# A change to a kernel

A Trainium2 kernel in raw Bass. Each change is traced through the code before it is run; then its result is given, and at the end why.

## The inputs

From the reference program:

~~~python
kernel_name = 'mk_gnn_resnorm_d1_gnn_r32_dfb0d1'
_drawn_inputs = setup_inputs
def setup_inputs(seed: int=0):
    np.random.seed(seed)
    _w = jnp.asarray
    def _rec_inputs():
        import jax
        import jax.numpy as jnp
        _gk = jax.random.key(seed)
        x = 0.0001712 + 1 * jax.random.normal(jax.random.fold_in(_gk, 1), (3125, 16), jnp.float32)
        src = jax.random.randint(jax.random.fold_in(_gk, 2), (100000,), 0, 3125, jnp.int32)
        dst = jax.random.randint(jax.random.fold_in(_gk, 3), (100000,), 0, 3125, jnp.int32)
        _o = jnp.argsort(dst, stable=True)
        src = src[_o]
        dst = dst[_o]
        edge_attr_6 = jax.random.uniform(jax.random.fold_in(_gk, 11), (100000, 6), jnp.float32, 0.0, 1)
        return (x, src, dst, edge_attr_6)
    x, src, dst, edge_attr_6 = _rec_inputs()
    def _L0_gnn_setup():
        import jax, jax.numpy as jnp
        import numpy as np
        LATENT = 16
        KDIM = 128
        EDIM = 6
        DEPTH = 4
        N_NODES = 50000
        N_EDGES = 25000
        def _kernel_net(edge_attr, kW1, kb1, kW2, kb2, kW3, kb3):
            h = jax.nn.gelu(edge_attr @ kW1 + kb1)
            h = jax.nn.gelu(h @ kW2 + kb2)
            return h @ kW3 + kb3
        key = jax.random.key(seed)
        ks = jax.random.split(key, 12)
        inp = {'nodes': jax.random.normal(ks[0], (N_NODES, LATENT), dtype=jnp.float32), 'edge_index': jax.random.randint(ks[1], (2, N_EDGES), 0, N_NODES, dtype=jnp.int64), 'edge_attr': jax.random.uniform(ks[2], (N_EDGES, EDIM), dtype=jnp.float32), 'kW1': jax.random.normal(ks[3], (EDIM, KDIM), dtype=jnp.float32) / np.sqrt(EDIM), 'kb1': jnp.zeros((KDIM,), dtype=jnp.float32), 'kW2': jax.random.normal(ks[4], (KDIM, KDIM), dtype=jnp.float32) / np.sqrt(KDIM), 'kb2': jnp.zeros((KDIM,), dtype=jnp.float32), 'kW3': jax.random.normal(ks[5], (KDIM, LATENT * LATENT), dtype=jnp.float32) / np.sqrt(KDIM), 'kb3': jnp.zeros((LATENT * LATENT,), dtype=jnp.float32), 'root_W': jax.random.normal(ks[6], (DEPTH, LATENT, LATENT), dtype=jnp.float32) / np.sqrt(LATENT), 'root_b': jnp.zeros((DEPTH, LATENT), dtype=jnp.float32)}
        return inp
    _L0_gnn_all = _L0_gnn_setup()
    _L0_gnn_in = {k: v for k, v in _L0_gnn_all.items() if k in ('kW1', 'kb1', 'kW2', 'kb2', 'kW3', 'kb3', 'root_W', 'root_b')}
    del _L0_gnn_all
    return {'x': x, 'src': src, 'dst': dst, 'edge_attr_6': edge_attr_6, 'L0_gnn_kW1': _L0_gnn_in['kW1'], 'L0_gnn_kb1': _L0_gnn_in['kb1'], 'L0_gnn_kW2': _L0_gnn_in['kW2'], 'L0_gnn_kb2': _L0_gnn_in['kb2'], 'L0_gnn_kW3': _L0_gnn_in['kW3'], 'L0_gnn_kb3': _L0_gnn_in['kb3'], 'L0_gnn_root_W': _L0_gnn_in['root_W'], 'L0_gnn_root_b': _L0_gnn_in['root_b']}
def setup_inputs(seed=0):
    import zlib
    import numpy as np
    out = dict(_drawn_inputs(seed))
    spreads = {'L0_gnn_kb1': (0.0, 0.443),
     'L0_gnn_kb2': (0.0, 0.1),
     'L0_gnn_kb3': (0.0, 0.1),
     'L0_gnn_root_b': (0.0, 0.1)}
    factors = {'edge_attr_6': 3.866}
    for name, (base, spread) in spreads.items():
        noise = np.random.default_rng([zlib.crc32(name.encode()), seed]).standard_normal(out[name].shape)
        drawn = base * np.exp(spread * noise) if base else spread * noise
        out[name] = jnp.asarray(drawn.astype(out[name].dtype))
    for name, factor in factors.items():
        out[name] = (out[name] * factor).astype(out[name].dtype)
    return out
~~~

## The kernel

This version passes the check below. Parts that the changes do not touch are left out, as marked.

~~~python
import concourse.bass as bass
from concourse import mybir
# ... lines 3 to 8 stand in the diff
ACT = mybir.ActivationFunctionType
AX = mybir.AxisListType
# ... lines 11 to 16 stand in the diff
    lo = -(-n_nodes // P)
# ... lines 18 to 29 stand in the diff
def at_least(eng, sem, value):
    if not isinstance(value, int) or value > 0:
        eng.wait_ge(sem, value)
def gnn_kernel(nc, x, src, dst, edge_attr, kW1, kb1, kW2, kb2, kW3, kb3, root_W, root_b, consts, out):
    N, LAT = x.shape
    E, ED = edge_attr.shape
    K = kW2.shape[0]
    DEPTH = root_W.shape[0]
    d = layout(N, E, LAT)
    LO, HI, NT, NG, RB = d["LO"], d["HI"], d["NT"], d["NG"], d["RB"]
    cols, ncols = constants(N, E, LAT)
    NW = -(-N // SL)
    FULL, REST = E // P, E % P
    NL = LO * LAT
    NLD = NL + LO
# ... lines 45 to 53 stand in the diff
        def sb(name, shape, dt=F32):
            return ctx.enter_context(nc.sbuf_tensor(name, shape, dt))
        def sem(name):
            return ctx.enter_context(nc.semaphore(name))
        cst = sb("cst", [P, ncols])
        ident = cst[:, cols["ident"][0]:cols["ident"][1]]
        slot_tile = cst[:, cols["slot_tile"][0]:cols["slot_tile"][1]]
        slot = cst[:, cols["slot"][0]:cols["slot"][1]]
        slots = cst[:, cols["slots"][0]:cols["slots"][1]]
# ... lines 63 to 73 stand in the diff
        rb = sb("rb", [P, DEPTH, LAT])
        rows_i = sb("rows_i", [P, 2, RB, P], I32)
        rows_f = sb("rows_f", [P, 2, RB, P])
# ... lines 77 to 80 left out
        wide_any = sb("wide_any", [P, 1])
        narrow = sb("narrow", [P, 1])
# ... lines 83 to 88 stand in the diff
        rel = sb("rel", [P, NT])
        picked = sb("picked", [P, NG, TG])
# ... lines 91 to 95 left out
        attrT = sb("attrT", [P, 4 * P])
        h1 = [sb(f"h1_{b}", [K, 4 * P]) for b in range(2)]
        h2T = [sb(f"h2T_{b}", [K, 4 * P]) for b in range(2)]
# ... lines 99 to 108 stand in the diff
        hot_lo = sb("hot_lo", [P, LO], BF16)
        spread = [sb(f"spread{b}", [P, 3, NLD], BF16) for b in range(2)]
# ... lines 111 to 121 left out
        bank = [ctx.enter_context(nc.psum_tensor(f"bank{i}", [P, 512], F32)) for i in range(8)]
        ps_g = bank[0:2]
# ... lines 124 to 135 stand in the diff
        attr_loaded = first_sem
        attr_turned = sem("attr_turned")
        attrT_ready = sem("attrT_ready")
        mm1_done = sem("mm1_done")
        h1_ready = sem("h1_ready")
        mm2_done = sem("mm2_done")
        h2T_ready = sem("h2T_ready")
        h2_turned = sem("h2_turned")
        h2_ready = sem("h2_ready")
        h2_stored = [sem("h2_stored0"), sem("h2_stored1")]
        h2_loaded = [sem("h2_loaded0"), sem("h2_loaded1")]
        ix_ready = sem("ix_ready")
        gathers_begun = sem("gathers_begun")
# ... lines 149 to 154 stand in the diff
        xsum_copied = sem("xsum_copied")
        slot_done = sem("slot_done")
        hot_ready = sem("hot_ready")
        split_step = sem("split_step")
        slot_read = sem("slot_read")
# ... lines 160 to 168 stand in the diff
                @block.gpsimd
                def _(pool):
                    pool.dma_reset()
                    for s in every:
                        pool.sem_clear(s)
        def setup():
            block = ctx2.enter_context(nc.Block())
            @block.sync
            def _(sp):
# ... lines 178 to 184 stand in the diff
                    sp.dma_start(w1[32 * j:32 * j + ED, :], kW1).then_inc(s_load, 16)
                x_rows = x.rearrange("(h l) f -> h (l f)", l=LO)
                sp.dma_start(x0[0:HI, :, :].rearrange("p l f -> p (l f)"), x_rows).then_inc(s_load, 16)
                sp.dma_start(xn[0:HI, :, :].rearrange("p l f -> p (l f)"), x_rows).then_inc(s_load, 16)
# ... lines 189 to 195 left out
                for w, a in enumerate((src, dst)):
                    whole = FULL // P
                    if whole:
                        sp.dma_start(rows_i[:, w, 0:whole, :],
                                     a[0:whole * P * P].rearrange("(g r e) -> r g e", r=P, e=P)).then_inc(s_rows, 16)
                    more = FULL - whole * P
                    if more:
                        sp.dma_start(rows_i[0:more, w, whole, :],
                                     a[whole * P * P:FULL * P].rearrange("(r e) -> r e", e=P)).then_inc(s_rows, 16)
# ... lines 205 to 211 stand in the diff
                pool.memset(root[:, :, :], 0.0).then_inc(s_fill, 1)
                pool.memset(rows_i[:, 0, :, :], 0).then_inc(s_fill, 1)
                pool.memset(rows_i[:, 1, :, :], int(NOWHERE)).then_inc(s_fill, 1)
                pool.memset(ones[:, :], 1.0).then_inc(s_fill, 1)
# ... lines 216 to 221 stand in the diff
                def link(ins):
# ... lines 223 to 231 stand in the diff
                link(nc.vector.tensor_reduce(most[:, :], real[:, :, :], AX.X, ALU.max))
                link(nc.vector.tensor_tensor(wide[:, :], most[:, :], least[:, :], ALU.subtract))
# ... lines 234 to 237 left out
                for r in range(RB):
                    n = min(P, NT - r * P)
                    at = slice(r * P, r * P + n)
# ... lines 241 to 255 stand in the diff
                    nc.tensor.matmul(bank[r % 2][:, 0:P], ones[:, :], diag[:, r, :], start=True, stop=True)
                    nc.tensor.transpose(bank[r % 2][:, P:2 * P], rows_f[:, 0, r, :], ident)
                    nc.tensor.transpose(bank[r % 2][:, 2 * P:3 * P], rows_f[:, 1, r, :], ident).then_inc(s_mm, 1)
                nc.tensor.matmul(bank[2][:, 0:1], ones[:, :], wide_any[:, :], start=True, stop=True).then_inc(s_mm, 1)
        def windows(new_base):
            with nc.Block() as block:
                @block.vector
                def _(dve):
                    done = [0]
                    def link(ins):
                        done[0] += 1
                        ins.then_inc(s_chain, 1)
                        dve.wait_ge(s_chain, done[0])
# ... lines 269 to 279 left out
                    link(nc.vector.tensor_reduce(node_hi[:, :], below[:, :, :], AX.X, ALU.add))
                    link(nc.vector.tensor_scalar(node_hi[:, :], node_hi[:, :], -1.0, None, ALU.add))
# ... lines 282 to 288 stand in the diff
                step(0, 0, 0)
                step(1, 1, 0)
# ... lines 291 to 297 stand in the diff
                    sp.wait_ge(h2_ready, 4 * (g + 1))
                    sp.dma_start(h2_dram[bass.ds(g * P, P), :], h2[b][:, :, :].rearrange("p t k -> p (t k)"))\
                      .then_inc(h2_stored[b], 16)
                def step(g, b, half):
                    if not with_mlp:
# ... lines 303 to 311 stand in the diff
                                         .rearrange("(t e) f -> e t f", e=P)).then_inc(attr_loaded[b], 16)
                        if REST:
                            sp.dma_start(attr[b][0:REST, t, 0:ED], edge_attr[FULL * P:E, :]).then_inc(attr_loaded[b], 16)
# ... lines 315 to 320 left out
                if with_mlp:
                    store(NG - 1, 0)
                    sp.wait_ge(h2_stored[0], 16 * (NG - NG // 2))
                    sp.wait_ge(h2_stored[1], 16 * (NG // 2))
            last_loads = 16 * (bool(FULL - (NG - 1) * TG) + bool(REST))
# ... lines 326 to 361 stand in the diff
                        nc.scalar.copy(g_sb[b][:, 4 * j:4 * j + 4, :, :].rearrange("k t s i -> k (t s i)"),
                                       ps_g[j % 2][:, :]).then_inc(g_copied, 1)
# ... lines 364 to 369 stand in the diff
                steps = 5
                def spread_slots(g, b):
# ... lines 372 to 390 left out
                    for s in range(3):
                        nc.vector.tensor_tensor(
                            spread[b][:, s, 0:NL].rearrange("p (l o) -> p l o", o=LAT),
                            hot_lo[:, :].unsqueeze(2).to_broadcast([P, LO, LAT]),
                            part[s][:, 0:LAT].unsqueeze(1).to_broadcast([P, LO, LAT]), ALU.mult)
# ... lines 396 to 425 stand in the diff
                            xs[b][:, t, :, :],
# ... lines 427 to 432 stand in the diff
                nc.vector.tensor_tensor(agg[0:HI, :], agg[0:HI, :], ps_agg[0:HI, 0:NLD], ALU.add)
# ... lines 434 to 445 stand in the diff
                    last.then_inc(attr_turned, 1)
                    pe.wait_ge(attrT_ready, g + 1)
                    for n in range(6):
# ... lines 449 to 459 left out
                        if n >= 2:
# ... lines 461 to 463 left out
                            for q in range(4):
                                last = nc.tensor.transpose(ps_t[:, P * q:P * (q + 1)],
                                                           h2T[m % 2][:, P * q:P * (q + 1)], ident)
                            last.then_inc(h2_turned, 1)
                def scatter(g, b):
                    pe.wait_ge(spread_ready, g + 1)
                    known = isinstance(g, int)
                    for s in range(3):
                        n = NLD if s == 0 else NL
                        last = nc.tensor.matmul(ps_agg[0:HI, 0:n], hot_hi[b][:, :], spread[b][:, s, 0:n],
# ... lines 474 to 484 stand in the diff
                        at_least(pe, g_copied, g * 4 + (j - 1))
                        for t in range(4):
                            last = nc.tensor.matmul(ps_g[j % 2][:, P * t:P * (t + 1)], h2[b][:, 4 * j + t, :],
                                                    xs[b][:, 4 * j + t, :, :].rearrange("p s i -> p (s i)"),
# ... lines 489 to 502 stand in the diff
                        nc.tensor.matmul(ps_slot, g_sb[b][:, :, :, i].rearrange("k t s -> k (t s)"), w3[:, LAT * i:LAT * (i + 1)],
# ... lines 504 to 513 stand in the diff
                def _(dve):
                    done = [0]
                    def link(ins):
                        done[0] += 1
                        ins.then_inc(s_chain, 1)
                        dve.wait_ge(s_chain, done[0])
# ... lines 520 to 532 left out
                    dve.wait_ge(s_mm, 2 * NCB)
                    link(nc.vector.tensor_tensor(pre[0:HI, :, :], pre[0:HI, :, :],
                                                 bank[2][0:HI, 0:NL].rearrange("p (l o) -> p l o", o=LAT), ALU.add))
# ... lines 536 to 541 stand in the diff
                    for c in range(NCB):
                        n = min(CB, NL - c * CB)
                        if c >= 2:
                            pe.wait_ge(s_copied, c)
                        nc.tensor.transpose(bank[c % 2][0:n, 0:HI], xn_f[0:HI, c * CB:c * CB + n],
                                            ident[0:HI, 0:HI]).then_inc(s_mm, 1)
                    for c in range(NCB):
                        n = min(CB, NL - c * CB)
                        pe.wait_ge(s_copied, c + 2)
                        nc.tensor.matmul(bank[2][0:HI, c * CB:c * CB + n], xT[0:n, c, :], root_l[0:n, 0:n],
                                         start=True, stop=True).then_inc(s_mm, 1)
                @block.scalar
                def _(act):
                    act.wait_ge(s_chain, 6)
                    nc.scalar.activation(xn[0:HI, :, :], pre[0:HI, :, :], ACT.Gelu_apprx_tanh).then_inc(s_load, 1)
                @block.sync
                def _(sp):
                    sp.wait_ge(s_load, 1)
# ... lines 560 to 565 stand in the diff
                @block.vector
                def _(dve):
                    done = [0]
                    def link(ins):
                        done[0] += 1
                        ins.then_inc(s_chain, 1)
                        dve.wait_ge(s_chain, done[0])
                    y, m, v = pre[0:HI, :, :], mean[0:HI, :], var[0:HI, :]
                    wide3 = [HI, LO, LAT]
                    link(nc.vector.tensor_tensor(y, x0[0:HI, :, :], xn[0:HI, :, :], ALU.add))
                    link(nc.vector.tensor_reduce(m, y, AX.X, ALU.add))
                    link(nc.vector.tensor_scalar(m, m, 1.0 / LAT, None, ALU.mult))
                    link(nc.vector.tensor_tensor(y, y, m.unsqueeze(2).to_broadcast(wide3), ALU.subtract))
                    link(nc.vector.tensor_tensor(sq[0:HI, :, :], y, y, ALU.mult))
                    link(nc.vector.tensor_reduce(v, sq[0:HI, :, :], AX.X, ALU.add))
                    link(nc.vector.tensor_scalar(v, v, 1.0 / LAT, EPS, ALU.mult, ALU.add))
                    dve.wait_ge(s_mm, 1)
                    link(nc.vector.reciprocal(v, mean[0:HI, :]))
                    link(nc.vector.tensor_tensor(y, y, v.unsqueeze(2).to_broadcast(wide3), ALU.mult))
                @block.scalar
                def _(act):
                    act.wait_ge(s_chain, 7)
                    nc.scalar.activation(mean[0:HI, :], var[0:HI, :], ACT.Sqrt).then_inc(s_mm, 1)
                @block.sync
                def _(sp):
                    sp.wait_ge(s_chain, 9)
                    sp.dma_start(out.rearrange("(h l) f -> h (l f)", l=LO),
                                 pre[0:HI, :, :].rearrange("p l f -> p (l f)")).then_inc(s_rows, 16)
                    sp.wait_ge(s_rows, 16)
        ctx2 = ExitStack()
        with ctx2:
# ... lines 597 to 608 stand in the diff
        update(0)
# ... lines 610 to 616 left out
def constant_table(n_nodes, n_edges, lat):
    import numpy as np
    d = layout(n_nodes, n_edges, lat)
    cols, n = constants(n_nodes, n_edges, lat)
    p = np.arange(P)
    table = np.zeros((P, n), np.float32)
    for name, v in (("ident", np.eye(P)),
                    ("slot_tile", p[:, None] // SL == np.arange(TG)[None]),
                    ("slot", (p % SL)[:, None]),
# ... lines 626 to 632 stand in the diff
    import numpy as np
# ... lines 634 to 647 left out
~~~

## The check

Each version is built for the chip and then run in the instruction-level simulator with its race detector on. The run must end, and the outputs must be finite and agree with the reference within bounds. A version can fail by a data race, a semaphore race, a deadlock, NaN or inf, wrong values, a read of memory that it has not written, or a refusal by the build. The simulator fills memory that was never written with NaN and refuses most reads of bytes that still belong to an earlier tile. The race detector takes semaphore waits and drains, with what follows from them, as order. Queue order serves between TensorE's matmuls and transposes, except in the row-tile case below; on another engine it does not order a compute instruction's write after an earlier compute instruction's read, whatever the distance. It also counts as data races, when nothing orders them, two engines on one PSUM bank and 32-partition quadrant, reads included; two matmuls from different row tiles of one tiling mode into one bank and quadrant; and two Pool instructions in which different Q7 cores both read or both write the same 16 partitions, the cores being counted from each operand's start partition. A wait on an engine's compute instruction covers its earlier compute instructions. Most reads of SBUF or PSUM bytes last written under another tensor's name are refused, padding included.

## Change 1, to the kernel above

~~~diff
--- before.py
+++ after.py
@@ -3,6 +3,7 @@
 from contextlib import ExitStack
 F32 = mybir.dt.float32
 BF16 = mybir.dt.bfloat16
+F16 = mybir.dt.float16
 I32 = mybir.dt.int32
 U32 = mybir.dt.uint32
 ALU = mybir.AluOpType
@@ -11,6 +12,10 @@
 P = 128
 TG = 16
 SL = 8
+PART = 9
+NPICK = 6
+BANK_PICKS = 3
+MAGIC = 1.5 * 2 ** 23
 NOWHERE = 1.0e6
 EPS = 1e-5
 def layout(n_nodes, n_edges, lat):
@@ -18,12 +23,14 @@
     hi = n_nodes // lo
     assert hi * lo == n_nodes and (lat + 1) * lo <= 512
     tiles = -(-n_edges // (P * TG)) * TG
-    return dict(LO=lo, HI=hi, NT=tiles, NG=tiles // TG, RB=-(-tiles // P))
+    return dict(LO=lo, HI=hi, NT=tiles, NG=tiles // TG, RB=-(-tiles // P),
+                NC=-(-n_nodes // (PART * P)))
 def constants(n_nodes, n_edges, lat):
     d = layout(n_nodes, n_edges, lat)
     at, cols = 0, {}
     for name, n in (("ident", P), ("slot_tile", TG), ("slot", 1), ("slots", SL),
-                    ("first_of_hi", d["HI"]), ("his", d["HI"]), ("los", d["LO"])):
+                    ("first_of_hi", d["HI"]), ("his", d["HI"]), ("los", d["LO"]),
+                    ("parts", PART), ("chunk_hi", d["NC"])):
         cols[name] = (at, at + n)
         at += n
     return cols, at
@@ -45,9 +52,12 @@
     PER = TG * LAT
     CB = 8 * LAT
     NCB = -(-NL // CB)
-    PAIRS = (NG - 3) // 2
-    assert NG % 2 == 1 and NG >= 5 and K == P and TG * SL == P
+    NC = d["NC"]
+    PL = PART * LAT
+    PAIRS = (NG - 5) // 2
+    assert NG % 2 == 1 and NG >= 7 and K == P and TG * SL == P
     nodes_dram = nc.dram_tensor("nodes_scratch", (N, LAT), F32).ap()
+    part_dram = nc.dram_tensor("src_part_scratch", (NT, P), F16).ap()
     h2_dram = nc.dram_tensor("h2_scratch", (NG * P, TG * K), F32).ap()
     ctx = ExitStack()
     with ctx:
@@ -63,11 +73,14 @@
         first_of_hi = cst[:, cols["first_of_hi"][0]:cols["first_of_hi"][1]]
         his = cst[:, cols["his"][0]:cols["his"][1]]
         los = cst[:, cols["los"][0]:cols["los"][1]]
+        parts = cst[:, cols["parts"][0]:cols["parts"][1]]
+        chunk_hi = cst[:, cols["chunk_hi"][0]:cols["chunk_hi"][1]]
         ones = sb("ones", [P, P])
+        one_b = sb("one_b", [P, 1], BF16)
         w1 = sb("w1", [P, K])
         w2 = sb("w2", [K, K])
         w3 = sb("w3", [K, LAT * LAT])
-        b3 = sb("b3", [LAT, LAT])
+        b3 = sb("b3", [3 * LAT, LAT])
         b1 = sb("b1", [K, 1])
         b2 = sb("b2", [K, 1])
         root = sb("root", [P, DEPTH, P])
@@ -83,6 +96,11 @@
         flag = sb("flag", [P, 1], I32)
         diag = sb("diag", [P, RB, P])
         src_e = sb("src_e", [P, NT], U32)
+        src_f = sb("src_f", [P, NT])
+        src_hi = sb("src_hi", [P, NT])
+        src_part = sb("src_part", [P, NT])
+        row_hi = sb("row_hi", [P, RB, P])
+        row_hi16 = sb("row_hi16", [P, RB, P], F16)
         dst_e = sb("dst_e", [P, NT])
         base0 = sb("base0", [P, NT])
         base = sb("base", [P, NT])
@@ -99,10 +117,19 @@
         h2 = [sb(f"h2_{b}", [P, TG, K]) for b in range(2)]
         ix = [sb(f"ix{b}", [P, TG], U32) for b in range(2)]
         xe = [sb(f"xe{b}", [P, TG, LAT]) for b in range(2)]
-        in_slot = [sb(f"in_slot{b}", [P, TG, SL]) for b in range(2)]
+        in_slot = [sb(f"in_slot{b}", [P, TG, SL], BF16) for b in range(2)]
+        xp = [sb(f"xp{b}", [P, TG, 3, LAT], BF16) for b in range(2)]
+        x_left = sb("x_left", [P, 2, TG, LAT])
+        hi_all = [sb(f"hi_all{b}", [P, NPICK * P], F16) for b in range(2)]
+        hot_src = [sb(f"hot_src{b}", [P, NC, NPICK * P], BF16) for b in range(2)]
+        hot_part = [sb(f"hot_part{b}", [P, NPICK, PART], BF16) for b in range(2)]
+        masked = sb("masked", [P, NPICK, PART, LAT])
+        table_f = sb("table_f", [P, NC, PL])
+        table_left = sb("table_left", [P, NC, PL])
+        table = sb("table", [P, NC, 3, PL], BF16)
         xs = [sb(f"xs{b}", [P, TG, SL, LAT]) for b in range(2)]
         g_sb = [sb(f"g_sb{b}", [K, TG, SL, LAT]) for b in range(2)]
-        xsum = sb("xsum", [LAT, P])
+        xsum = sb("xsum", [3 * LAT, P])
         part = [sb(f"part{s}", [P, LAT + 1], BF16) for s in range(3)]
         left = [sb(f"left{s}", [P, LAT]) for s in range(2)]
         hot_hi = [sb(f"hot_hi{b}", [P, HI], BF16) for b in range(2)]
@@ -124,12 +151,15 @@
         ps_agg = bank[2]
         ps_slot = bank[3][:, 0:LAT]
         ps_deg = bank[3][:, LAT:LAT + 1]
-        ps_xsum = bank[4][0:LAT, 0:P]
+        ps_xsum = bank[4][0:3 * LAT, 0:P]
         ps_attr, ps_1, ps_2, ps_t = bank[4:8]
+        ps_pick = bank[5:7]
         s_chain = sem("s_chain")
         s_load = sem("s_load")
         s_fill = sem("s_fill")
         s_rows = sem("s_rows")
+        s_hi = sem("s_hi")
+        s_hi_out = sem("s_hi_out")
         s_mm = sem("s_mm")
         s_copied = sem("s_copied")
         first_sem = [sem("attr_loaded0"), sem("attr_loaded1")]
@@ -149,6 +179,12 @@
         gathered = [sem("gathered0"), sem("gathered1")]
         in_slot_ready = sem("in_slot_ready")
         xs_ready = sem("xs_ready")
+        x_split = sem("x_split")
+        hi_loaded = [sem("hi_loaded0"), sem("hi_loaded1")]
+        hot_src_ready = sem("hot_src_ready")
+        picked_done = sem("picked_done")
+        masked_ready = sem("masked_ready")
+        selected = sem("selected")
         g_done = sem("g_done")
         g_copied = sem("g_copied")
         xsum_done = sem("xsum_done")
@@ -160,9 +196,10 @@
         spread_ready = sem("spread_ready")
         scattered = sem("scattered")
         agg_ready = sem("agg_ready")
-        every = [s_chain, s_load, s_fill, s_rows, s_mm, s_copied, *attr_loaded, attr_turned, attrT_ready,
+        every = [s_chain, s_load, s_fill, s_rows, s_hi, s_hi_out, s_mm, s_copied, *attr_loaded, attr_turned, attrT_ready,
                  mm1_done, h1_ready, mm2_done, h2T_ready, h2_turned, h2_ready, *h2_stored, *h2_loaded,
-                 ix_ready, gathers_begun, *gathered, in_slot_ready, xs_ready, g_done, g_copied, xsum_done, xsum_copied,
+                 ix_ready, gathers_begun, *gathered, in_slot_ready, xs_ready, x_split, *hi_loaded,
+                 hot_src_ready, picked_done, masked_ready, selected, g_done, g_copied, xsum_done, xsum_copied,
                  slot_done, hot_ready, split_step, slot_read, spread_ready, scattered, agg_ready]
         def clear_counts():
             with nc.Block() as block:
@@ -178,7 +215,8 @@
                 sp.dma_start(cst[:, :], consts).then_inc(s_load, 16)
                 sp.dma_start(w2[:, :], kW2).then_inc(s_load, 16)
                 sp.dma_start(w3[:, :], kW3).then_inc(s_load, 16)
-                sp.dma_start(b3[:, :], kb3.rearrange("(i o) -> i o", i=LAT)).then_inc(s_load, 16)
+                for s in range(3):
+                    sp.dma_start(b3[LAT * s:LAT * (s + 1), :], kb3.rearrange("(i o) -> i o", i=LAT)).then_inc(s_load, 16)
                 sp.dma_start(b1[:, :], kb1.rearrange("(k a) -> k a", a=1)).then_inc(s_load, 16)
                 sp.dma_start(b2[:, :], kb2.rearrange("(k a) -> k a", a=1)).then_inc(s_load, 16)
                 for j in range(4):
@@ -205,7 +243,14 @@
                     if REST:
                         sp.dma_start(rows_i[more:more + 1, w, whole, 0:REST],
                                      a[FULL * P:E].rearrange("(r e) -> r e", r=1)).then_inc(s_rows, 16)
-                sp.wait_ge(s_load, 16 * 21)
+                sp.wait_ge(s_hi, 1)
+                whole, more = NT // P, NT % P
+                sp.dma_start(part_dram[0:whole * P, :].rearrange("(g r) e -> r g e", r=P),
+                             row_hi16[:, 0:whole, :]).then_inc(s_hi_out, 16) if whole else None
+                if more:
+                    sp.dma_start(part_dram[whole * P:NT, :], row_hi16[0:more, whole, :]).then_inc(s_hi_out, 16)
+                sp.wait_ge(s_load, 16 * 23)
+                sp.wait_ge(s_hi_out, 16 * (bool(whole) + bool(more)))
             n_rows = 16 * 2 * (bool(FULL // P) + bool(FULL % P) + bool(REST))
             @block.gpsimd
             def _(pool):
@@ -216,6 +261,8 @@
                 for b in range(2):
                     pool.memset(attr[b][:, :, :], 0.0)
                 pool.memset(agg[:, :], 0.0)
+                pool.memset(table_f[:, :, :], 0.0)
+                pool.memset(one_b[:, :], 1.0)
             @block.vector
             def _(dve):
                 done = [0]
@@ -223,9 +270,15 @@
                     done[0] += 1
                     ins.then_inc(s_chain, 1)
                     dve.wait_ge(s_chain, done[0])
-                dve.wait_ge(s_load, 16 * 21)
+                dve.wait_ge(s_load, 16 * 23)
                 dve.wait_ge(s_rows, n_rows)
                 link(nc.vector.tensor_copy(rows_f[:, :, :, :], rows_i[:, :, :, :]))
+                def divide(hi, of):
+                    link(nc.vector.tensor_scalar(hi, of, 1.0 / PART, -(PART - 1) / 2 / PART, ALU.mult, ALU.add))
+                    link(nc.vector.tensor_scalar(hi, hi, MAGIC, None, ALU.add))
+                    link(nc.vector.tensor_scalar(hi, hi, -MAGIC, None, ALU.add))
+                divide(row_hi[:, :, :], rows_f[:, 0, :, :])
+                nc.vector.tensor_copy(row_hi16[:, :, :], row_hi[:, :, :]).then_inc(s_hi, 1)
                 link(nc.vector.tensor_reduce(least[:, :], rows_f[:, 1, :, :], AX.X, ALU.min))
                 link(nc.vector.scalar_tensor_tensor(real[:, :, :], rows_f[:, 1, :, :], NOWHERE / 2,
                                                     rows_f[:, 1, :, :], ALU.is_lt, ALU.mult))
@@ -241,15 +294,19 @@
                     dve.wait_ge(s_mm, r + 1)
                     nc.vector.tensor_copy(base0[:, at], bank[r % 2][:, 0:n])
                     nc.vector.tensor_copy(src_e[:, at], bank[r % 2][:, P:P + n])
+                    nc.vector.tensor_copy(src_f[:, at], bank[r % 2][:, P:P + n])
                     nc.vector.tensor_copy(dst_e[:, at], bank[r % 2][:, 2 * P:2 * P + n]).then_inc(s_copied, 1)
                 dve.wait_ge(s_mm, RB + 1)
                 link(nc.vector.tensor_copy(flag[:, :], bank[2][:, 0:1]))
                 link(nc.vector.tensor_scalar(narrow[:, :], bank[2][:, 0:1], 0.5, None, ALU.is_lt))
-                nc.vector.tensor_scalar(base0[:, :], base0[:, :], narrow[:, :], None, ALU.mult)
+                link(nc.vector.tensor_scalar(base0[:, :], base0[:, :], narrow[:, :], None, ALU.mult))
+                divide(src_hi[:, :], src_f[:, :])
+                nc.vector.scalar_tensor_tensor(src_part[:, :], src_hi[:, :], -float(PART), src_f[:, :],
+                                               ALU.mult, ALU.add)
             @block.tensor
             def _(pe):
                 pe.wait_ge(s_fill, 4)
-                pe.wait_ge(s_chain, 7 + RB)
+                pe.wait_ge(s_chain, 10 + RB)
                 for r in range(RB):
                     if r >= 2:
                         pe.wait_ge(s_copied, r - 1)
@@ -282,7 +339,10 @@
                     link(nc.vector.scalar_tensor_tensor(node_lo[:, :], node_hi[:, :], -float(LO), node[:, :],
                                                         ALU.mult, ALU.add))
             clear_counts()
-        def edge_pass(table, with_mlp):
+        def edge_pass(rows, with_mlp):
+            n_pick = 0 if with_mlp else NPICK
+            n_banks = n_pick // BANK_PICKS
+            n_dma = TG - n_pick
             block_ctx = nc.Block()
             block = block_ctx.__enter__()
             def over_groups(eng, step):
@@ -291,7 +351,10 @@
                 with eng.Fori(1, 1 + PAIRS) as h:
                     step(h * 2, 0, h)
                     step(h * 2 + 1, 1, h)
-                step(NG - 1, 0, (NG - 1) // 2)
+                for g in range(NG - 3, NG):
+                    step(g, g % 2, g // 2)
+            def last_group(g):
+                return isinstance(g, int) and g == NG - 1
             @block.sync
             def _(sp):
                 def store(g, b):
@@ -303,9 +366,13 @@
                         at_least(sp, g_done, 4 * (g - 1))
                         sp.dma_start(h2[b][:, :, :].rearrange("p t k -> p (t k)"),
                                      h2_dram[bass.ds(g * P, P), :]).then_inc(h2_loaded[b], 16)
+                        at_least(sp, hot_src_ready, g - 1)
+                        sp.dma_start(hi_all[b][:, :], part_dram[bass.ds(g * TG + n_dma, n_pick), :]
+                                     .rearrange("t e -> (t e)").unsqueeze(0).to_broadcast([P, n_pick * P]))\
+                          .then_inc(hi_loaded[b], 16)
                         return
                     at_least(sp, attr_turned, g - 1)
-                    if isinstance(g, int) and g == NG - 1:
+                    if last_group(g):
                         t = FULL - g * TG
                         if t:
                             sp.dma_start(attr[b][:, 0:t, 0:ED], edge_attr[g * TG * P:FULL * P, :]
@@ -326,36 +393,38 @@
             @block.gpsimd
             def _(pool):
                 def step(g, b, half):
-                    at_least(pool, gathered[b], half * (16 * TG))
+                    at_least(pool, gathered[b], half * (16 * n_dma))
                     nc.gpsimd.tensor_copy(ix[b][:, :], src_e[:, bass.ds(g * TG, TG)]).then_inc(ix_ready, 1)
                     pool.wait_ge(ix_ready, g + 1)
                     at_least(pool, xs_ready, g - 1)
                     at_least(pool, xsum_done, g - 1)
                     pool.sem_inc(gathers_begun, 1)
-                    for t in range(TG):
-                        pool.indirect_dma_start(out=xe[b][:, t, :], out_offset=None, in_=table,
+                    for t in range(n_dma):
+                        pool.indirect_dma_start(out=xe[b][:, t, :], out_offset=None, in_=rows,
                                                 in_offset=bass.IndirectOffsetOnAxis(ap=ix[b][:, t:t + 1], axis=0))\
                             .then_inc(gathered[b], 16)
                 over_groups(pool, step)
-                pool.wait_ge(gathered[0], (NG - NG // 2) * 16 * TG)
-                pool.wait_ge(gathered[1], (NG // 2) * 16 * TG)
+                pool.wait_ge(gathered[0], (NG - NG // 2) * 16 * n_dma)
+                pool.wait_ge(gathered[1], (NG // 2) * 16 * n_dma)
             @block.scalar
             def _(act):
+                def mlp(g):
+                    for n in range(5):
+                        if n < 4:
+                            i = g * 4 + n
+                            act.wait_ge(mm1_done, i + 1)
+                            at_least(act, mm2_done, i - 1)
+                            nc.scalar.activation(h1[n % 2][:, :], ps_1[:, :], ACT.Gelu_apprx_tanh,
+                                                 bias=b1[:, :]).then_inc(h1_ready, 1)
+                        if n > 0:
+                            i, m = g * 4 + (n - 1), n - 1
+                            act.wait_ge(mm2_done, i + 1)
+                            at_least(act, h2_turned, i - 1)
+                            nc.scalar.activation(h2T[m % 2][:, :], ps_2[:, :], ACT.Gelu_apprx_tanh,
+                                                 bias=b2[:, :]).then_inc(h2T_ready, 1)
                 def step(g, b, half):
-                    if with_mlp:
-                        for n in range(5):
-                            if n < 4:
-                                i = g * 4 + n
-                                act.wait_ge(mm1_done, i + 1)
-                                at_least(act, mm2_done, i - 1)
-                                nc.scalar.activation(h1[n % 2][:, :], ps_1[:, :], ACT.Gelu_apprx_tanh,
-                                                     bias=b1[:, :]).then_inc(h1_ready, 1)
-                            if n > 0:
-                                i, m = g * 4 + (n - 1), n - 1
-                                act.wait_ge(mm2_done, i + 1)
-                                at_least(act, h2_turned, i - 1)
-                                nc.scalar.activation(h2T[m % 2][:, :], ps_2[:, :], ACT.Gelu_apprx_tanh,
-                                                     bias=b2[:, :]).then_inc(h2T_ready, 1)
+                    if with_mlp and not last_group(g):
+                        mlp(g + 1)
                     at_least(act, slot_done, g - 1)
                     for j in range(4):
                         act.wait_ge(g_done, g * 4 + (j + 1))
@@ -364,6 +433,8 @@
                     act.wait_ge(xsum_done, g + 1)
                     at_least(act, slot_done, g)
                     nc.scalar.copy(xsum[:, :], ps_xsum).then_inc(xsum_copied, 1)
+                if with_mlp:
+                    mlp(0)
                 over_groups(act, step)
             @block.vector
             def _(dve):
@@ -396,30 +467,57 @@
                     nc.vector.tensor_tensor(spread[b][:, 0, NL:NLD], hot_lo[:, :],
                                             part[0][:, LAT:LAT + 1].to_broadcast([P, LO]), ALU.mult)\
                         .then_inc(spread_ready, 1)
-                def step(g, b, half):
-                    first = isinstance(g, int) and g == 0
-                    if with_mlp:
-                        dve.wait_ge(attr_turned, g + 1)
-                        at_least(dve, mm1_done, g * 4)
-                        nc.vector.tensor_copy(attrT[:, :], ps_attr[:, :]).then_inc(attrT_ready, 1)
-                    if not first:
-                        spread_slots(g - 1, 1 - b)
-                    if with_mlp:
-                        at_least(dve, g_done, 4 * (g - 1))
-                        at_least(dve, h2_stored[b], half * 16)
-                        for j in range(4):
-                            dve.wait_ge(h2_turned, g * 4 + (j + 1))
-                            nc.vector.tensor_copy(
-                                h2[b][:, :, :].rearrange("p (q j) k -> p j q k", j=4)[:, j, :, :],
-                                ps_t[:, :].rearrange("p (q k) -> p q k", k=K)).then_inc(h2_ready, 1)
+                def mlp_copies(g, b, half):
+                    dve.wait_ge(attr_turned, g + 1)
+                    at_least(dve, mm1_done, g * 4)
+                    nc.vector.tensor_copy(attrT[:, :], ps_attr[:, :]).then_inc(attrT_ready, 1)
+                    at_least(dve, g_done, 4 * (g - 1))
+                    at_least(dve, h2_stored[b], half * 16)
+                    for j in range(4):
+                        dve.wait_ge(h2_turned, g * 4 + (j + 1))
+                        nc.vector.tensor_copy(
+                            h2[b][:, :, :].rearrange("p (q j) k -> p j q k", j=4)[:, j, :, :],
+                            ps_t[:, :].rearrange("p (q k) -> p q k", k=K)).then_inc(h2_ready, 1)
+                def hot_sources(g, b, half):
+                    at_least(dve, picked_done, (g - 1) * n_banks)
+                    at_least(dve, selected, (g - 1) * n_banks)
+                    nc.vector.tensor_tensor(
+                        hot_part[b][:, :, :],
+                        src_part[:, bass.ds(g * TG + n_dma, n_pick)].unsqueeze(2).to_broadcast([P, n_pick, PART]),
+                        parts.unsqueeze(1).to_broadcast([P, n_pick, PART]), ALU.is_equal)
+                    dve.wait_ge(hi_loaded[b], half * 16 + 16)
+                    for c in range(NC):
+                        last = nc.vector.tensor_scalar(hot_src[b][:, c, :], hi_all[b][:, :], chunk_hi[:, c:c + 1],
+                                                       None, ALU.is_equal)
+                    last.then_inc(hot_src_ready, 1)
+                def select(g, b, half):
+                    at_least(dve, x_split, (g - 1) * 5)
+                    dve.wait_ge(hot_src_ready, g + 1)
+                    for j in range(n_banks):
+                        t = slice(BANK_PICKS * j, BANK_PICKS * (j + 1))
+                        dve.wait_ge(picked_done, g * n_banks + (j + 1))
+                        at_least(dve, selected, (g - 1) * n_banks + (j + 1))
+                        nc.vector.tensor_tensor(
+                            masked[:, t, :, :],
+                            ps_pick[j][:, 0:BANK_PICKS * PL].rearrange("p (t l f) -> p t l f", t=BANK_PICKS, l=PART),
+                            hot_part[b][:, t, :].unsqueeze(3).to_broadcast([P, BANK_PICKS, PART, LAT]), ALU.mult)\
+                            .then_inc(masked_ready, 1)
+                        dve.wait_ge(masked_ready, g * n_banks + (j + 1))
+                        nc.vector.tensor_reduce(xe[b][:, n_dma + BANK_PICKS * j:n_dma + BANK_PICKS * (j + 1), :],
+                                                masked[:, t, :, :].rearrange("p t l f -> p t f l"), AX.X, ALU.add)\
+                            .then_inc(selected, 1)
+                def slot_products(g, b, half):
                     at_least(dve, xsum_done, g - 1)
+                    at_least(dve, slot_done, g - 1)
                     at_least(dve, g_done, 4 * (g - 1))
                     nc.vector.tensor_tensor(in_slot[b][:, :, :],
                                             rel[:, bass.ds(g * TG, TG)].unsqueeze(2).to_broadcast([P, TG, SL]),
                                             slots.unsqueeze(1).to_broadcast([P, TG, SL]), ALU.is_equal)\
                         .then_inc(in_slot_ready, 1)
                     dve.wait_ge(in_slot_ready, g + 1)
-                    dve.wait_ge(gathered[b], half * (16 * TG) + 16 * TG)
+                    dve.wait_ge(gathered[b], half * (16 * n_dma) + 16 * n_dma)
+                    if n_pick:
+                        dve.wait_ge(selected, (g + 1) * n_banks)
                     for q in range(4):
                         t = slice(4 * q, 4 * q + 4)
                         last = nc.vector.tensor_tensor(
@@ -427,6 +525,32 @@
                             xe[b][:, t, :].unsqueeze(2).to_broadcast([P, 4, SL, LAT]),
                             in_slot[b][:, t, :].unsqueeze(3).to_broadcast([P, 4, SL, LAT]), ALU.mult)
                     last.then_inc(xs_ready, 1)
+                    of = xe[b][:, :, :]
+                    for s in range(3):
+                        nc.vector.tensor_copy(xp[b][:, :, s, :], of).then_inc(x_split, 1)
+                        if s < 2:
+                            dve.wait_ge(x_split, g * 5 + (2 * s + 1))
+                            nc.vector.tensor_tensor(x_left[:, s, :, :], of, xp[b][:, :, s, :], ALU.subtract)\
+                                .then_inc(x_split, 1)
+                            dve.wait_ge(x_split, g * 5 + (2 * s + 2))
+                            of = x_left[:, s, :, :]
+                def step(g, b, half):
+                    if with_mlp and not last_group(g):
+                        mlp_copies(g + 1, 1 - b, half + b)
+                    slot_products(g, b, half)
+                    if not (isinstance(g, int) and g == 0):
+                        spread_slots(g - 1, 1 - b)
+                    if n_pick:
+                        if not last_group(g):
+                            select(g + 1, 1 - b, half + b)
+                        if not isinstance(g, int) or g + 2 < NG:
+                            hot_sources(g + 2, b, half + 1)
+                if with_mlp:
+                    mlp_copies(0, 0, 0)
+                if n_pick:
+                    hot_sources(0, 0, 0)
+                    hot_sources(1, 1, 0)
+                    select(0, 0, 0)
                 over_groups(dve, step)
                 spread_slots(NG - 1, 0)
                 dve.wait_ge(scattered, NG)
@@ -434,12 +558,12 @@
             @block.tensor
             def _(pe):
                 def mlp(g, b, half):
-                    if isinstance(g, int) and g == NG - 1:
+                    if last_group(g):
                         pe.wait_ge(attr_loaded[b], half * 16 + last_loads)
                     else:
                         pe.wait_ge(attr_loaded[b], half * 16 + 16)
                     at_least(pe, attrT_ready, g)
-                    at_least(pe, xsum_copied, g)
+                    at_least(pe, xsum_copied, g - 1)
                     for q in range(4):
                         last = nc.tensor.transpose(ps_attr[:, P * q:P * (q + 1)],
                                                    attr[b][:, 4 * q:4 * q + 4, :].rearrange("p t f -> p (t f)"), ident)
@@ -474,11 +598,26 @@
                                                 start=known and g == 0 and s == 0,
                                                 stop=known and g == NG - 1 and s == 2)
                     last.then_inc(scattered, 1)
+                def pick(g, b):
+                    pe.wait_ge(hot_src_ready, g + 1)
+                    for j in range(n_banks):
+                        at_least(pe, selected, (g - 1) * n_banks + (j + 1))
+                        for t in range(BANK_PICKS):
+                            e = (BANK_PICKS * j + t) * P
+                            for c in range(NC):
+                                for s in range(3):
+                                    last = nc.tensor.matmul(ps_pick[j][:, PL * t:PL * (t + 1)],
+                                                            hot_src[b][:, c, e:e + P], table[:, c, s, :],
+                                                            start=(c == 0 and s == 0), stop=(c == NC - 1 and s == 2))
+                        last.then_inc(picked_done, 1)
                 def step(g, b, half):
                     if with_mlp:
-                        mlp(g, b, half)
+                        if not last_group(g):
+                            mlp(g + 1, 1 - b, half + b)
                         pe.wait_ge(h2_ready, 4 * (g + 1))
                     else:
+                        if not last_group(g):
+                            pick(g + 1, 1 - b)
                         pe.wait_ge(h2_loaded[b], half * 16 + 16)
                     pe.wait_ge(xs_ready, g + 1)
                     for j in range(4):
@@ -489,14 +628,15 @@
                                                     start=True, stop=True)
                         last.then_inc(g_done, 1)
                     at_least(pe, xsum_copied, g)
+                    pe.wait_ge(x_split, g * 5 + 5)
+                    if with_mlp and not last_group(g):
+                        pe.wait_ge(attrT_ready, g + 2)
                     for t in range(TG):
-                        last = nc.tensor.matmul(ps_xsum[:, SL * t:SL * (t + 1)], xe[b][:, t, :], in_slot[b][:, t, :],
-                                                start=True, stop=True)
+                        last = nc.tensor.matmul(ps_xsum[:, SL * t:SL * (t + 1)], xp[b][:, t, :, :].rearrange("p s f -> p (s f)"),
+                                                in_slot[b][:, t, :], start=True, stop=True)
                     last.then_inc(xsum_done, 1)
-                    if not (isinstance(g, int) and g == 0):
-                        scatter(g - 1, 1 - b)
                     at_least(pe, split_step, g * 5)
-                    nc.tensor.matmul(ps_deg, in_slot[b][:, :, :].rearrange("p t s -> p (t s)"), ones[:, 0:1],
+                    nc.tensor.matmul(ps_deg, in_slot[b][:, :, :].rearrange("p t s -> p (t s)"), one_b[:, :],
                                      start=True, stop=True)
                     pe.wait_ge(g_copied, g * 4 + 4)
                     for i in range(LAT):
@@ -504,10 +644,37 @@
                                          start=(i == 0), stop=False)
                     pe.wait_ge(xsum_copied, g + 1)
                     nc.tensor.matmul(ps_slot, xsum[:, :], b3[:, :], start=False, stop=True).then_inc(slot_done, 1)
+                    if not (isinstance(g, int) and g == 0):
+                        scatter(g - 1, 1 - b)
+                if with_mlp:
+                    mlp(0, 0, 0)
+                else:
+                    pick(0, 0)
                 over_groups(pe, step)
                 scatter(NG - 1, 0)
             block_ctx.__exit__(None, None, None)
             clear_counts()
+        hi_rows, hi_rest = N // PART, N % PART
+        n_table = bool(hi_rows // P) + bool(hi_rows % P) + bool(hi_rest)
+        def load_table(sp, nodes):
+            whole, more = hi_rows // P, hi_rows % P
+            if whole:
+                sp.dma_start(table_f[:, 0:whole, :], nodes[0:whole * P * PART, :]
+                             .rearrange("(c p l) f -> p c (l f)", p=P, l=PART)).then_inc(s_rows, 16)
+            if more:
+                sp.dma_start(table_f[0:more, whole, :], nodes[whole * P * PART:hi_rows * PART, :]
+                             .rearrange("(p l) f -> p (l f)", l=PART)).then_inc(s_rows, 16)
+            if hi_rest:
+                sp.dma_start(table_f[more:more + 1, whole, 0:hi_rest * LAT], nodes[hi_rows * PART:N, :]
+                             .rearrange("(p l) f -> p (l f)", p=1)).then_inc(s_rows, 16)
+        def split_table(dve, link, loaded):
+            dve.wait_ge(s_rows, loaded)
+            of = table_f[:, :, :]
+            for s in range(3):
+                link(nc.vector.tensor_copy(table[:, :, s, :], of))
+                if s < 2:
+                    link(nc.vector.tensor_tensor(table_left[:, :, :], of, table[:, :, s, :], ALU.subtract))
+                    of = table_left[:, :, :]
         def update(layer):
             with nc.Block() as block:
                 @block.vector
@@ -536,6 +703,7 @@
                     dve.wait_ge(s_copied, 1)
                     link(nc.vector.tensor_tensor(pre[0:HI, :, :], pre[0:HI, :, :],
                                                  rb_l[0:HI, :].unsqueeze(1).to_broadcast([HI, LO, LAT]), ALU.add))
+                    split_table(dve, link, 16 + 16 * n_table)
                 @block.tensor
                 def _(pe):
                     xn_f = xn[:, :, :].rearrange("p l f -> p (l f)")
@@ -560,6 +728,8 @@
                     sp.dma_start(nodes_dram.rearrange("(h l) f -> h (l f)", l=LO),
                                  xn[0:HI, :, :].rearrange("p l f -> p (l f)")).then_inc(s_rows, 16)
                     sp.wait_ge(s_rows, 16)
+                    load_table(sp, nodes_dram)
+                    sp.wait_ge(s_rows, 16 + 16 * n_table)
             clear_counts()
         def finish():
             with nc.Block() as block:
@@ -597,12 +767,28 @@
             setup()
         clear_counts()
         general = nc.values_load(flag[0:1, 0:1], min_val=0, max_val=RB * P)
+        def first_table():
+            with nc.Block() as block:
+                @block.sync
+                def _(sp):
+                    load_table(sp, x)
+                @block.vector
+                def _(dve):
+                    done = [0]
+                    def link(ins):
+                        done[0] += 1
+                        ins.then_inc(s_chain, 1)
+                        dve.wait_ge(s_chain, done[0])
+                    split_table(dve, link, 16 * n_table)
+            clear_counts()
         def other_windows(table):
             with nc.If(general > 0):
                 with nc.Fori(1, NW):
                     windows("next")
                     edge_pass(table, False)
                 windows("first")
+        if NPICK:
+            first_table()
         windows("first")
         edge_pass(x, True)
         other_windows(x)
@@ -626,7 +812,9 @@
                     ("slots", np.arange(SL)[None]),
                     ("first_of_hi", d["LO"] * np.arange(d["HI"])[None]),
                     ("his", np.arange(d["HI"])[None]),
-                    ("los", np.arange(d["LO"])[None])):
+                    ("los", np.arange(d["LO"])[None]),
+                    ("parts", np.arange(PART)[None]),
+                    ("chunk_hi", p[:, None] + P * np.arange(d["NC"])[None])):
         table[:, cols[name][0]:cols[name][1]] = v
     return table
 def kernel(**inputs):
~~~

### Trace

1. Hunks, in order.
 - Constants: `F16`, `PART=9`, `NPICK=6`, `BANK_PICKS=3`, `MAGIC`. `NC`, `PL` and the const columns `parts` and `chunk_hi` are new, and `PAIRS` becomes (NG-5)//2.
 - New DRAM `part_dram`. New SBUF: `src_f`, `src_hi`, `src_part`, `row_hi`, `row_hi16`, `xp`, `x_left`, `hi_all`, `hot_src`, `hot_part`, `masked`, `table_f`, `table_left`, `table`. `in_slot` turns BF16; `b3` and `xsum` grow to 48 rows.
 - PSUM: `ps_xsum` is 48 rows of bank 4, and `ps_pick` is banks 5 and 6. Eight semaphores join `every`.
 - Setup: three b3 loads, the quotient of src, and a store to `part_dram`.
 - edge_pass: the MLP runs one group ahead; in later passes 6 of 16 tiles are picked by matmul; x is split in three; scatter moves after the slot matmul.
 - update and first_table load and split `table`.

2. Sizes. N=3125 gives LO=25, HI=125, NLD=425. E=100000 gives NT=784, NG=49, RB=7. NC=ceil(3125/1152)=3 and PL=144. Three picks use 432 fp32, inside a 512-column bank. PAIRS=22: the loop runs g=2..45 and the tail 46, 47, 48, with g%2 and g//2 right. FULL=781, REST=32.

3. Setup counts. b3 goes from one load to three, 21 to 23 on `s_load`, in both waits. `divide` adds three links before the PE's wait, and 7+RB becomes 10+RB; the row_hi16 copy increments `s_hi` and not `s_chain`. Could SP's `sp.wait_ge(s_hi, 1)` block a load that DVE needs? All printed loads and row loads are issued above it, so no. `part_dram`: whole=6, more=16, two stores, and `s_hi_out` waits for 32.

4. Quotient. For v=9q+r the first step gives q+(r-4)/9, at most 4/9 from q; adding and subtracting MAGIC in separate fp32 instructions rounds to q. q≤347 is exact in fp16. `row_hi` reads `rows_f[:, 0]`, all of it filled by memset plus loads. `src_f` is copied without a link, but the later linked `flag` copy is waited on, and that wait covers earlier DVE work. src_part = src_f-9*src_hi, with every column 0..783 written.

5. Table. hi_rows=347, hi_rest=2, whole=2, more=91: three DMAs, n_table=3. Row 91 of chunk 2 gets 32 values; the rest is memset in setup's block. The node in chunk c, row p, column l is (128c+p)*9+l, matching `chunk_hi`=p+128c. In update, SP waits 16 on `s_rows` for the nodes store, then loads; DVE waits 64. ACT's wait for chain 6 is unaffected by links after it, and DVE's new wait needs ACT, which needs only those six: no cycle. first_table waits 48, after `clear_counts`.

6. Bank 4, shared by `ps_attr` and `ps_xsum`. PE step g runs mlp(g+1), whose wait is `xsum_copied >= g`: group g-1 has been copied out. Then xsum(g) overwrites the bank; has DVE read attr(g+1)? `pe.wait_ge(attrT_ready, g + 2)` is present. ACT's read of group g-1 and DVE's attrT read cannot meet, since the latter needs `attr_turned` after that same PE wait.

7. Deadlock in the MLP pass. Prologue: PE, ACT and DVE each do group 0. Step g on DVE: mlp_copies(g+1) needs mm1_done 4(g+1) and g_done 4g, both from PE's earlier steps, plus `h2_stored` with half+b. At g=2: group 3, half 1, one store of group 1; at g=3: group 4, half 2. Correct. SP's lines around the call of store are left out; the last store, NG-1, fits a store one group behind. PE's last mlp(48) comes from int g=47, so `last_loads` is used: 24*16+32.
 ACT runs mlp(g+1) before the g_sb copies, PE runs mlp(g+1) before the g matmuls: the same order. PE's deg waits split_step 5g, from spread_slots(g-1) on DVE step g, which follows slot_products(g) and needs nothing later of PE.

8. Deadlock in the pick pass. Prologue: hot_sources(0), (1), select(0); SP's hi loads 0 and 1 need no later event, and PE begins with pick(0). Step g: PE pick(g+1) needs hot_src_ready g+2, made on DVE step g-1, and selected 2g+j+1, made by select(g) there too. DVE select(g+1) needs only that pick. hot_sources(g+2) needs SP step g+2, which needs g_done 4(g+1) and hot_src_ready g+1; slot_products(g) already enabled PE. At g=46 it calls 48; at 47 it skips. Closed.

9. Reuse of buffers.
 - `hot_src[b]`: picked_done 2(g-1) covers group g-2. `hot_part[b]`: selected 2(g-1) likewise. `hi_all[b]`: hot_src_ready g-1.
 - `ps_pick[j]` and `masked`: selected (g-1)*2+j+1, incremented by the reduce behind the multiply.
 - `xe[b]` tail: select waits x_split 5(g-1), so group g-2's splits, and the earlier xs multiplies, are done.
 - `xe[b]` head: x is now read after `xs_ready`; does the gather wait for that? It waits `xsum_done g-1`, and PE's xsum waited x_split 5(g-2)+5, so yes.
 - `x_left[0]` is rewritten after a wait for 5g+1, `x_left[1]` after 5g+3; both exceed the older readers' counts.
 - `in_slot[b]` is read by deg after xsum_done; `slot_done g-1` is added for it.

10. Does moving scatter remove an order? Formerly spread_ready g stood before deg; now `at_least(pe, split_step, g * 5)` alone guards DVE's reads of bank 3. The lines that read `ps_slot` and `ps_deg` are left out. The printed `steps = 5` and the count 5g say all five steps of group g-1 are done; a wait covers earlier DVE work. spread's own wait on scattered is also unseen, yet scatter(g-2) runs at PE step g-1, one step before spread_slots(g) needs that buffer.

11. Operands. xp (48 columns) by in_slot, both bf16; deg is bf16 by bf16; the slot bias is fp32, K=48, from partition 0 with xsum rows s*16+f and b3 repeated thrice, so the parts sum. Pick: bf16 one-hot by three bf16 parts, accumulating per region; start for the next t clears bits only of finished regions, since the PSUM page says bits, not data, are cleared. The select multiply has one PSUM input, as the same page requires. Edge columns in `hi_all` come from tiles g*16+10..15, the same tiles as `src_part` and the xe tail.

12. Space. New tensors total about 41 KiB per partition; some older sizes are left out, so the total cannot be formed; the printed ones leave room under the usable 208 KiB.

13. Weighing. Nothing printed fails. The riskiest new access is xsum(g) writing bank 4 after attr(g+1) was put there, closed by `pe.wait_ge(attrT_ready, g + 2)`. What remains is bank 3's guard by split_step and the space total, both partly unseen. The forecast is a pass.

Verdict before the run: it passes the check (chance of passing: 77 in 100).

### Result

The version passed the check.

## Why change 1 passed

A near version deadlocked:

~~~text
DeadlockException: Deadlock detected!
simulate(): machine quiescent with 13 timeline(s) still parked — deadlock:
  Core 0: PE waits for ACT, ACT waits for PE.
  The program has branches, so an instruction said to be still to come may never run.
  Core 0: PE is stuck at I-1786 (Matmult, kernel.py:568): xsum_copied (Sem138) is 0 and must be >= 1. ACT I-1031 (TensorCopy, kernel.py:435) would add 1, but comes 20 instructions after I-999, where ACT is stuck; 27 more instructions would add to it.
[cut]
~~~

From that version to this one:

~~~diff
--- before.py
+++ after.py
@@ -564,5 +564,5 @@
                         pe.wait_ge(attr_loaded[b], half * 16 + 16)
                     at_least(pe, attrT_ready, g)
-                    at_least(pe, xsum_copied, g)
+                    at_least(pe, xsum_copied, g - 1)
                     for q in range(4):
                         last = nc.tensor.transpose(ps_attr[:, P * q:P * (q + 1)],
~~~

Running the MLP one group ahead could most easily have broken at bank 4, which holds both `ps_attr` and `ps_xsum`. On the PE, step g calls `mlp(g + 1, 1 - b, half + b)` before that step's own xsum matmuls. Inside, `at_least(pe, xsum_copied, g - 1)` receives g+1, so it asks for g: the xsum of group g-1 has been copied out. PE's earlier step made that xsum, so the wait can be met.

The near version kept `at_least(pe, xsum_copied, g)`. Its `mlp(1)` in step 0 then asked for one xsum copy, but the xsum of group 0 is issued later in that same step. The message shows this: PE is stuck with `xsum_copied` at 0, needing 1, and the ACT copy that would add it comes 20 instructions after ACT's stuck point. ACT's own wait is not named; likely it is `mm1_done` for its `mlp(1)`, placed before the g_sb and xsum copies.

The other direction is kept by `pe.wait_ge(attrT_ready, g + 2)`; `pe.wait_ge(attrT_ready, g + 1)` inside `mlp` already asks for the same value when called with g+1.

The rule comes from the code and the message: a wait in an in-order stream must not need what that stream issues later.

On a chip. No chip run of this version is shown, and a pass in the simulator leaves that open.

The trace in hindsight. Step 6 decided it: it put the wait's value in step g at `xsum_copied >= g` and named both directions on bank 4. Step 7, the deadlock check, did not test that wait against the xsum issued later in the same PE step, which is where the near version hung.

Step 10 is false in "one step before spread_slots(g) needs that buffer": `spread_slots(g)` runs in DVE step g+1, and scatter(g-2) in PE step g-1, two steps earlier. The conclusion stands. Step 1 miscounts in "Eight semaphores join `every`": `hi_loaded` holds two, so nine join, and its list of new SBUF leaves out `one_b`. Neither slip bears on the verdict.

Step 10 and the end of step 7's DVE argument rested on left-out lines of `spread_slots`, step 7 also on SP's lines around the store call, and step 12 on unseen sizes. The pass settles these for the check: bank 3's guard held and the space sufficed.

To carry over. When a stage is moved one group ahead in an in-order engine's stream, re-evaluate every count inside it with the shifted argument, and check at the first trip that no wait needs an event its own engine issues later.
